# A change to a kernel

A Trainium2 kernel in raw Bass. Each change is traced through the code before it is run; then its result is given, and at the end why.

## The inputs

From the reference program:

~~~python
kernel_name = 'mk_seq_preln_d1_jaxref_r4_6a69b6'
~~~

The reference program's inputs, by name, type and shape:

~~~text
L0_attn_x: float32 [2, 1024, 512]
L0_attn_w_qkv: float32 [512, 1536]
L0_attn_w_out: float32 [512, 512]
L0_attn_decay_param: float32 [16]
L0_ffn_gate_w: float32 [512, 8]
L0_ffn_w_gate: float32 [8, 512, 352]
L0_ffn_w_up: float32 [8, 512, 352]
L0_ffn_w_down: float32 [8, 352, 512]
L0_ffn_sw_gate: float32 [512, 704]
L0_ffn_sw_up: float32 [512, 704]
L0_ffn_sw_down: float32 [704, 512]
~~~

## The kernel

This version passes the check below. Parts that the changes do not touch are left out, as marked.

~~~python
from contextlib import ExitStack
import concourse.bass as bass
from concourse import mybir
P = 128
F32 = mybir.dt.float32
F32R = mybir.dt.float32r
F16 = mybir.dt.float16
BF16 = mybir.dt.bfloat16
I32 = mybir.dt.int32
U32 = mybir.dt.uint32
ALU = mybir.AluOpType
ACT = mybir.ActivationFunctionType
# ... lines 13 to 18 left out
def preln_decay_attention_moe(nc, x, w_qkv, w_out, decay, gate_w, w_gate, w_up, w_down,
                              sw_gate, sw_up, sw_down, out):
    B, S, D = x.shape
    T = B * S
    HEADS = decay.shape[0]
    DH = D // HEADS
    E, _, F = w_gate.shape
    KC = D // P
    NT = T // P
    BLK = 512
    TPB = BLK // P
    NB = T // BLK
    BPS = S // BLK
    HALVES = sw_gate.shape[1] // F
    assert HALVES == 2 and NT % 4 == 0 and D == BLK
# ... lines 34 to 43 stand in the diff
    PAIRS = E // 2
    SIDE = JOBS // PAIRS
    PAIR_AT = 5
    assert JOBS == 36 and PAIRS == 4
    is_pair = lambda r: r % SIDE == PAIR_AT
    pair_of = lambda r: r // SIDE
    JW = JOBS
# ... lines 51 to 54 left out
    with ExitStack() as ctx:
        def sb(name, shape, dt=F32, stack=ctx):
            return stack.enter_context(nc.sbuf_tensor(name, shape, dt))
        def psum(name, shape, dt=F32, stack=ctx):
            return stack.enter_context(nc.psum_tensor(name, shape, dt))
        def sem(name):
            return ctx.enter_context(nc.semaphore(name))
        ident = sb("ident", [P, P])
        GU = KC * F
        DN = FC * D
# ... lines 65 to 68 left out
        squares = sb("squares", [P, DN], BF16, apart)
        apart.close()
        xg_even = sb("xg_even", [P, 2 * KC, P], F16)
# ... lines 72 to 74 left out
        SETS = E + 1
# ... lines 76 to 78 left out
        scale = sb("scale", [P, SETS, 3])
# ... lines 80 to 90 left out
        silu_scale = sb("silu_scale", [P, SETS])
        hid_scale = sb("hid_scale", [P, SETS])
        y_scale = sb("y_scale", [P, SETS])
        x_in = sb("x_in", [P, 2, D])
        xT = x_in[:, :, :].bitcast(F16).rearrange("p b (c q) -> p b c q", q=P)
# ... lines 96 to 127 left out
        whole = ExitStack()
# ... lines 129 to 138 left out
        attn.close()
        moe = ExitStack()
# ... lines 141 to 150 stand in the diff
        zeros = msb("zeros", [P, D // 8])
        iota_e = msb("iota_e", [P, E])
# ... lines 153 to 197 left out
        GROUP = 4
# ... lines 199 to 211 left out
        job_silu = msb("job_silu", [P, JW])
        job_hid = msb("job_hid", [P, JW])
# ... lines 214 to 217 left out
        RING = 5
        ring = [psum(f"ring{i}", [P, BLK], stack=pa) for i in range(RING)]
        ps_den = psum("ps_den", [P, BLK], stack=pa)
        ps_gate = psum("ps_gate", [P, 512], stack=pa)
# ... lines 222 to 233 stand in the diff
            phik_s kv_s sk_s skv_s carry_s phiq_s qk_s num_s den_mm den_max rden_s ex_mm a_s ah_s
            al_s out_mm xr0 xr1 x2_s stat2 var2 veps2 rstd2_s shift2_s norm2_s hi2_s xn2_s xg0 xg1 gw_sq_s gw_mm gw_set
# ... lines 236 to 242 stand in the diff
        chunks = range(KC)
        ps_rank, ps_acc = ps_rt[:, 0:2 * P], ps_rt[:, 2 * P:2 * P + 3 * JW]
        DOWN_DMAS = 4
        FIRST_TABLE = 5
        RANK_UNIT = 5
        LAST_TABLE = FIRST_TABLE + TOPK * NT // 4 - 1
        table_choices = lambda u: [m for m in (2 * (u - 2 * FIRST_TABLE), 2 * (u - 2 * FIRST_TABLE) + 1)
# ... lines 250 to 258 left out
        shared_done = [shared[:, at:at + raw.shape[1]].bitcast(F16) for at, raw in zip(shared_at, shared_raw)]
        assert shared_at[-1] + GAP == HALVES * EXPERT
        pieces = [(E, m // HALVES, m % HALVES, raw, done) for m, (raw, done) in enumerate(zip(shared_raw, shared_done))]
        SHARED_PIECES = len(pieces)
        pieces += [(e, kind, 0, routed_raw[:, e, at:at + n], routed_done[:, e, 2 * at:2 * (at + n)])
                   for e in range(E) for kind, (at, n) in enumerate(((GATE_AT, GU), (UP_AT, GU), (DOWN_AT, DN)))]
        NORM_UNIT = 3
# ... lines 266 to 269 left out
        norm_unit = lambda u: SHARED_PIECES + u - NORM_UNIT if NORM_UNIT <= u < NORM_UNIT + 3 * E else None
        def split_pieces(u):
            return [SHARED_PIECES + 3 * e + i for e in range(E) for i in range(3) if split_unit(e) + i == u]
        assert len(pieces) == PIECES
# ... lines 274 to 280 stand in the diff
            if m < FREE_PARTS:
                return num[:, m // KC, m % KC, :]
# ... lines 283 to 317 left out
        def bank(eng, freed_by, value):
            m = len(release)
            if m >= RING:
# ... lines 321 to 326 stand in the diff
            return [(w[:, 0:(FC - 1) * D].rearrange("p (c d) -> p c d", d=D),
# ... lines 328 to 339 left out
        def _(pe):
            def split_product(ps, pairs, ready=None):
                steps = []
# ... lines 343 to 349 left out
            def column_norms(m):
                w = pieces[m][3]
                pe.wait_ge(s["fold_s"], m + 1)
                if m:
                    pe.wait_ge(s["max_s"], m)
                if not by_columns(m):
                    pe.matmul(norms_of(m), ones_h[:, :], row_sum_h[:, m:m + 1], start=True, stop=True)\
                        .then_inc(s["norm_mm"], 1)
                    return
                n = w.shape[1] // 4
                for k in range(2):
                    ins = pe.matmul(norms_of(m), ones_h[:, :], squares[:, k * n:(k + 1) * n],
                                    start=(k == 0), stop=(k == 1))
                ins.then_inc(s["norm_mm"], 1)
# ... lines 364 to 459 left out
            def gate(t):
                if t == 0:
                    pe.wait_ge(s["gw_l_s"], 1)
                    pe.wait_ge(s["max_s"], SHARED_PIECES)
                pe.wait_ge(*tile_sem("xg", t))
                xg = xg_even if t % 2 == 0 else xg_odd
                at = 2 * E * t
                for k in chunks:
                    pe.matmul(ps_gate[:, at:at + 2 * E], xg[:, k, :], gw_hl[:, k, :], start=(k == 0), stop=False)
                for k in chunks:
                    ins = pe.matmul(ps_gate[:, at:at + E], xg[:, KC + k, :], gw_hl[:, k, 0:E], start=False,
                                    stop=(k == KC - 1))
                ins.then_inc(s["gate_mm"], 1)
            x_halves = lambda b: [xT[:, b, h * KC:(h + 1) * KC] for h in range(2)]
            def product(ps, a, w, n, start, stop, inside=None):
                steps = [(i, j, k) for k in range(n) for i, j in ((0, 0), (0, 1), (1, 0))]
                for q, (i, j, k) in enumerate(steps):
                    if q == 3 and inside is not None:
                        inside()
                    ins = pe.matmul(ps, a[i][:, k, :], w(j, k), start=(start and q == 0),
                                    stop=(stop and q == len(steps) - 1))
                return ins
            def pair_product(ps, a, ws, n, inside=None):
                steps = [(i, j, k) for k in range(n) for i, j in ((0, 0), (0, 1), (1, 0))]
                for q, (i, j, k) in enumerate(steps):
                    if q == 3 and inside is not None:
                        inside()
                    for h in range(2):
                        rows = slice(HALF * h, HALF * (h + 1))
                        ins = pe.matmul(ps[rows, :], a[i][:, k, rows], ws[h](j, k), start=(q == 0),
                                        stop=(q == len(steps) - 1), tile_position=(0, HALF * h))
                return ins
            def gate_pair(u, t, tb, ws, inside=None):
                pe.wait_ge(s[f"xin{tb}"], 8 * (t - tb) + 16)
                pe.wait_ge(s["silu_s"], u)
                pair_product(ps_g[:, 0:F], x_halves(tb), ws, KC, inside).then_inc(s["g_mm"], 1)
            def up_pair(u, tb, ws):
                pe.wait_ge(s["hid_s"], u)
                pair_product(ps_u[:, 0:F], x_halves(tb), ws, KC).then_inc(s["u_mm"], 1)
            def down_pair(u, t, ws):
# ... lines 500 to 550 stand in the diff
                        lambda j, c: part(DOWN_AT, j, c, DN, D))
            def routed_unit(r):
                return expert_parts(routed_done, pe.value_load(job_e[0:1, bass.ds(r, 1)], min_val=0, max_val=E - 1))
            def routed_pair(r):
                pe.wait_ge(s["copied"], 3 * (pair_of(r) + 1))
                return list(zip(routed_unit(r), expert_parts(copy_done, pair_of(r) % HALVES)))
            def rank_tokens():
                pe.wait_ge(s["picked_s"], 1)
                flat = picked[:, :, :].rearrange("p t e -> p (t e)")
                pe.matmul(ps_rank[:, 0:P], tri[:, :], flat, start=True, stop=True).then_inc(s["route_mm"], 1)
                pe.matmul(ps_rank[:, P:2 * P], ones[:, :], flat, start=True, stop=True).then_inc(s["route_mm"], 1)
            def table_product(m, start=False, stop=False):
                g, i = m // GROUP, m % GROUP
                pe.wait_ge(s["hot_s"], g + 1)
                pe.matmul(ps_acc[:, :], hot_p[:, g % 2, i, :], hot_j[:, g % 2, i].rearrange("p a j -> p (a j)"),
                          start=start, stop=stop).then_inc(s["route_mm"], 1)
# ... lines 567 to 625 left out
            last = (NB - 1) * TPB
# ... lines 627 to 684 stand in the diff
                    up_pair(u + 1, 1 - b, up_w)
                else:
                    gate_w, up_w = routed_unit(r + 1)[0:2]
                    gate_product(u + 1, t + 1, 1 - b, gate_w, inside=lambda: turn_hidden(u))
                    up_product(u + 1, 1 - b, up_w)
# ... lines 690 to 709 stand in the diff
            def load_x(t):
                if t >= TPB:
                    sp.wait_ge(s["xn1"], t - 3 if t < 2 * TPB + 2 else t - 1)
                sp.dma_start(x_rows(t), xf[t * P:(t + 1) * P, :]).then_inc(x_loaded(t)[0], 16)
            def load_res(t):
                if t >= 2:
                    sp.wait_ge(s["x2_s"], t - 1)
                else:
                    sp.wait_ge(s["xn1"], 2 * TPB)
                sp.dma_start(x_res[:, t % 2, :], xf[t * P:(t + 1) * P, :]).then_inc(s[f"xr{t % 2}"], 16)
            def store_tile(t):
# ... lines 721 to 723 left out
                sp.dma_start(out[t * P:(t + 1) * P, :], x2[:, t % 2, :]).then_inc(s[f"x2_out{t % 2}"], 16)
            def turn_rows(t):
                sp.wait_ge(s["xn2_s"], t + 1)
                if t == 0:
                    sp.wait_ge(s["norm_mm"], SHARED_PIECES)
                if t >= 2:
                    sp.wait_ge(s["gate_mm"], t - 1)
                sp.dma_start_transpose((xg_even if t % 2 == 0 else xg_odd)[:, :, :], xn2_hl[:, t % 2, :])\
                    .then_inc(s[f"xg{t % 2}"], 16)
                sp.dma_start(xn2_d[t * P:(t + 1) * P, :], xn2_hl[:, t % 2, :]).then_inc(s[f"xn2_out{t % 2}"], 16)
# ... lines 734 to 740 stand in the diff
            def turn_gathered(r):
# ... lines 742 to 750 stand in the diff
                    sp.wait_ge(s["w_lo"], m - 3 - EARLY_W if turn_of(m) < 6 else m - 2 - EARLY_W)
                rows = slice((m % KC) * P, (m % KC + 1) * P)
                src = w_qkv[rows, part_cols(m)] if m < QKV_PARTS else w_out[rows, :]
                sp.dma_start(raw(m), src).then_inc(raw_in(m)[0], 16)
# ... lines 755 to 758 left out
            sp.dma_start(gw[:, :, :], gate_w.rearrange("(k p) e -> p k e", p=P)).then_inc(s["gw_in"], 16)
# ... lines 760 to 763 left out
            def load_shared(at, src, done):
                sp.dma_start(shared[:, GAP + HALVES * at:GAP + HALVES * (at + GU)]
                             .rearrange("p (k f) -> p k f", f=HALVES * F),
# ... lines 767 to 777 stand in the diff
            load_part(QKV_PARTS + 1)
            load_shared(UP_AT, sw_up, "shared_u")
            load_part(QKV_PARTS + 2)
            sp.wait_ge(s["over_0"], 1)
            sp.wait_ge(s["w_lo"], QKV_PARTS - EARLY_W)
# ... lines 783 to 785 left out
            for n in range(NB + 2):
# ... lines 787 to 812 left out
                elif n:
                    for j in (0, 1):
# ... lines 815 to 823 stand in the diff
            sp.wait_ge(s["yo_half"], 16 * PAIRS)
            for q in range(2):
                sp.wait_ge(s[f"yo{q}"], 16 * ((NT + JOBS - 1 - q) // 2 + 1))
        @block.gpsimd
        def _(pool):
            step = [0]
            def const(ins):
                step[0] += 1
                ins.then_inc(s["cst_a"], 1)
# ... lines 833 to 911 left out
            pool.nop().then_inc(s["cst_b"], 1)
# ... lines 913 to 919 stand in the diff
                pool.wait_ge(s["xn2_out0"], 8 * NT)
                pool.wait_ge(s["xn2_out1"], 8 * NT)
                if r >= 2:
                    pool.wait_ge(s[f"xin{b}"], 8 * (NT + r - b))
# ... lines 924 to 965 left out
        def _(act):
# ... lines 967 to 985 left out
            def hi_a(n, c):
                i = n * KC + c
                act.wait_ge(s["a_s"], i + 1)
                if n:
                    act.wait_ge(s["out_mm"], n * TPB)
                act.copy(at_h[:, c, :], num[:, n % 2, c, :]).then_inc(s["ah_s"], 1)
# ... lines 992 to 1004 left out
            def rows_2(t):
# ... lines 1006 to 1015 left out
                act.copy(xn2_hl[:, t % 2, 0:D], xn2[:, :]).then_inc(s["hi2_s"], 1)
            def square(m):
                x, kind, h, w, done = pieces[m]
                if m < SHARED_PIECES:
# ... lines 1020 to 1026 stand in the diff
                if m:
                    act.wait_ge(s["norm_mm"], m)
# ... lines 1029 to 1033 left out
            def upper(m):
                x, kind, h, w, done = pieces[m]
# ... lines 1036 to 1052 left out
            act.activation(dec[:, :], dec[:, :], ACT.Exp, scale=-1.0).then_inc(s["dec_e"], 1)
            act.wait_ge(s["gw_in"], 16)
# ... lines 1055 to 1073 stand in the diff
                    hi_w(QKV_PARTS + i)
                if 0 <= i - NORM_STEP < SHARED_PIECES:
# ... lines 1076 to 1078 left out
            for n in blocks:
# ... lines 1080 to 1116 left out
                next_x(hi_x, 3)
                phi_parts(n, 3, 1)
# ... lines 1119 to 1151 stand in the diff
                        load_expert(act, e)
                for m in split_pieces(u):
                    upper(m)
                if norm_unit(u) is not None:
                    square(norm_unit(u))
# ... lines 1157 to 1169 stand in the diff
            job_step(JOBS - 2, 0, ahead=1)
            job_step(JOBS - 1, 1, ahead=0)
        @block.vector
        def _(dve):
            loc = [0]
            def link(ins):
                loc[0] += 1
                ins.then_inc(s["d_route"], 1)
# ... lines 1178 to 1250 left out
                dve.tensor_scalar(den[:, :], ps_den[:, :], DEN_EPS, None, ALU.max).then_inc(s["den_max"], 1)
# ... lines 1252 to 1285 left out
            def residual_stats(t):
                b = t % 2
                dve.wait_ge(s["x2_s"], t + 1)
# ... lines 1289 to 1293 left out
                residual_stats(t)
            def lo_2(t):
# ... lines 1296 to 1323 stand in the diff
                setn[0] += 1
                ins.then_inc(s["d_set"], 1)
                dve.wait_ge(s["d_set"], setn[0])
            def fold(m):
                half = pieces[m][3].shape[1] // 2
# ... lines 1329 to 1334 left out
            def column_max(m):
                x, kind, h, w, done = pieces[m]
# ... lines 1337 to 1357 left out
            def split(m):
                x, kind, h, w, done = pieces[m]
                n = w.shape[1]
                dve.wait_ge(s["upper_s"], m + 1)
                dve.scalar_tensor_tensor(out=done[:, n:2 * n], in0=w, scalar=scale[:, x, kind:kind + 1],
                                         in1=done[:, 0:n], op0=ALU.mult, op1=ALU.subtract).then_inc(s["split_s"], 1)
# ... lines 1364 to 1403 left out
            for n in blocks:
# ... lines 1405 to 1463 left out
                if n < NB - 1:
# ... lines 1465 to 1478 stand in the diff
            divide_chunk(NB - 1, 3)
# ... lines 1480 to 1482 left out
            lo_2(t + 2)
# ... lines 1484 to 1499 stand in the diff
                both = ps_gate[:, 0:NT * 2 * E].rearrange("p (t e) -> p t e", e=2 * E)
# ... lines 1501 to 1514 left out
            def best_two():
                for t in range(NT):
                    ins = dve.max(top[:, t, :], score[:, t, :])
# ... lines 1518 to 1631 left out
            def of_jobs(out_ap, values, done):
# ... lines 1633 to 1635 left out
                dve.tensor_reduce(out_ap[:, :], past[:, 0:JW], AX_X, ALU.add).then_inc(s["tables_s"], 1)
                dve.wait_ge(s["tables_s"], done)
            def job_weights():
# ... lines 1639 to 1648 stand in the diff
                       RANK_UNIT: first_slots, 6: slots, 7: places, 8: lambda: experts(job_ef, whole_no, jobs_end),
                       9: lambda: (experts(job_el, left_no, left_end), job_experts()), 11: job_waits,
                       2 * LAST_TABLE + 2: tables, 2 * LAST_TABLE + 3: job_masks,
                       HALVES * NT - 4: lambda: of_jobs(job_silu, silu_scale, 2),
# ... lines 1653 to 1663 stand in the diff
                    column_max(norm_unit(u - 1))
                for e in range(E):
# ... lines 1666 to 1668 left out
                    split(m)
                if norm_unit(u) is not None:
# ... lines 1671 to 1681 stand in the diff
                dve.tensor_copy(copy_done[:, d % HALVES, part], routed_done[:, e, part]).then_inc(s["copied"], 1)
# ... lines 1683 to 1689 stand in the diff
            job_step(JOBS - 2, 0, ahead=1)
            job_step(JOBS - 1, 1, ahead=0)
_INS = ['L0_attn_x', 'L0_attn_w_qkv', 'L0_attn_w_out', 'L0_attn_decay_param', 'L0_ffn_gate_w', 'L0_ffn_w_gate',
        'L0_ffn_w_up', 'L0_ffn_w_down', 'L0_ffn_sw_gate', 'L0_ffn_sw_up', 'L0_ffn_sw_down']
def kernel(**inputs):
# ... lines 1695 to 1704 left out
    B, S, D = inputs['L0_attn_x'].shape
# ... lines 1706 to 1709 left out
~~~

## The check

Each version is built for the chip and then run in the instruction-level simulator with its race detector on. The run must end, and the outputs must be finite and agree with the reference within bounds. A version can fail by a data race, a semaphore race, a deadlock, NaN or inf, wrong values, a read of memory that it has not written, or a refusal by the build. The simulator fills memory that was never written with NaN and refuses most reads of bytes that still belong to an earlier tile.

## Change 1, to the kernel above

~~~diff
--- before.py
+++ after.py
@@ -34,10 +34,13 @@
     FC = (F + P - 1) // P
     FCOL = [P * c for c in range(FC - 1)] + [F - P]
     OVER = P * FC - F
-    SHARED_F = (P * FC, HALVES * F - P * FC)
-    SHARED_AT = (0, P * FC)
-    TWIN = P // 2
-    assert SHARED_F[1] == P * (FC - 1) + TWIN
+    WHOLE = HALVES * F // P
+    REST = HALVES * F - P * WHOLE
+    assert REST == P // 2
+    STEPS = WHOLE + 1
+    SBLOCKS = NT // 2
+    SHARED_STEPS = STEPS * SBLOCKS
+    SBLK = 2 * P
     TOPK = 2
     HALF = P // 2
     JOBS = ((TOPK * T + E * (HALF - 1)) // HALF + 1) // 2
@@ -141,10 +144,18 @@
         msb = lambda name, shape, dt=F32: sb(name, shape, dt, moe)
         logits = msb("logits", [P, NT, E])
         x_job = msb("x_job", [P, 2, 2 * D], F16)
-        silu = msb("silu", [P, SHARED_F[0]])
-        hid = msb("hid", [P, SHARED_F[0]])
-        hidT = msb("hidT", [P, 2, FC, P], F16)
-        y_job = msb("y_job", [P, 2, D])
+        SHARED_SILU = SBLK
+        SHARED_HID = 2 * SBLK * WHOLE + 2 * P
+        work = msb("work", [P, D + SHARED_SILU + SHARED_HID // 2])
+        y_job = work[:, 0:2 * D].rearrange("p (b d) -> p b d", b=2)
+        silu = work[:, 2 * D:2 * D + F]
+        hid = work[:, 2 * D + F:2 * D + 2 * F]
+        hidT = work[:, 2 * D + 2 * F:2 * D + 2 * F + FC * P].bitcast(F16).rearrange("p (h c q) -> p h c q", h=2, c=FC)
+        assert 2 * D + 2 * F + FC * P <= D + SHARED_SILU + SHARED_HID // 2
+        silu_sh = work[:, D:D + SHARED_SILU]
+        hid_sh = work[:, D + SHARED_SILU:D + SHARED_SILU + SHARED_HID // 2].bitcast(F16)
+        hid_whole = hid_sh[:, 0:2 * SBLK * WHOLE].rearrange("p (c h q) -> p c h q", c=WHOLE, h=2)
+        hid_rest = hid_sh[:, 2 * SBLK * WHOLE:SHARED_HID].rearrange("p (h q) -> p h q", h=2)
         routed = msb("routed", [P, GAP + E * EXPERT])
         tri = msb("tri", [P, P])
         ones = msb("ones", [P, P])
@@ -222,12 +233,12 @@
         pa.close()
         pm = ExitStack()
         turn_h = psum("turn_h", [P, 4, P], stack=pm)
-        psum("ps_free", [P, 512], stack=pm)
+        ps_y2 = psum("ps_y2", [P, 512], stack=pm)
         ps_y = psum("ps_y", [P, D], stack=pm)
         ps_u = psum("ps_u", [P, 512], stack=pm)
         ps_rt = psum("ps_rt", [P, 512], stack=pm)
         ps_g = psum("ps_g", [P, 512], stack=pm)
-        ps_norm = psum("ps_norm", [P, 512], stack=pm)
+        ps_u2 = psum("ps_u2", [P, 512], stack=pm)
         pm.close()
         names = """wk0 wk1 wk2 wk3 wk4 wk5 wk6 wk7 w_in0 w_in1 w_in2 w_last w_hi w_lo w_lo_e ones_s consts dec_in dec_e dec_1 dec_ok gw_in
             xl0 xl1 xs0 xs1 stat1 var1 veps1 rstd1 shift1 xn1 turned1 hi1 lo1 k_mm v_mm q_mm k_act q_act
@@ -236,7 +247,7 @@
             gw_h_s gw_l_s gate_mm logit_s x2_out0 x2_out1 xn2_out0 xn2_out1 pad_out cst_a cst_b shared_g shared_u shared_d
             over_0 w0 w1 w2 w3 w4 w5 w6 w7 square_s fold_s norm_mm max_s set_s upper_s split_s
             d_set d_route rt_exp rt_exp_in picked_s hot_s route_mm tables_s xin0 xin1 gin0
-            gin1 yo_half copied g_mm u_mm silu_s hid_s turned_h hidTh_s hidT_s hidT_rest hid_twin y_mm y_s yo0 yo1""".split()
+            gin1 yo_half copied g_mm u_mm silu_s hid_s turned_h hidTh_s hidT_s y_mm y_s yo0 yo1""".split()
         s = {n: sem(n) for n in names}
         block = ctx.enter_context(nc.Block())
         blocks = range(NB)
@@ -274,7 +285,7 @@
         by_columns = lambda m: pieces[m][1] == 0
         def norms_of(m):
             n = pieces[m][3].shape[1] // 4 if by_columns(m) else 1
-            return ps_gate[:, P:P + n] if m < SHARED_PIECES else ps_norm[:, 0:n]
+            return ps_gate[:, P:P + n] if m < SHARED_PIECES else turn_h[:, :, :].rearrange("p c q -> p (c q)")[:, 0:n]
         FREE_PARTS = 2 * KC
         turn_of = lambda m: m - FREE_PARTS - (m >= QKV_PARTS)
         def raw(m):
@@ -321,6 +332,16 @@
                 eng.wait_ge(*release[m - RING])
             release.append((s[freed_by], value))
             return ring[m % RING]
+        def step_cols(h):
+            return SBLK if h % STEPS < WHOLE else P
+        def gate_bank(h):
+            return ps_g if h < STEPS or h % STEPS % 2 == 0 else ps_gate
+        def up_bank(h):
+            return ps_u if h % STEPS % 2 == 0 else ps_u2
+        def hidden_to(h, part):
+            n, c = divmod(h, STEPS)
+            return hid_whole[:, c, part, :] if c < WHOLE else hid_rest[:, part, :]
+        y_bank = lambda t: ps_y if t % 2 == 0 else ps_y2
         tile_sem = lambda pair, t: (s[f"{pair}{t % 2}"], 16 * (t // 2 + 1))
         def down_parts(w, src):
             full = (FC - 1) * P
@@ -500,51 +521,83 @@
                 pe.wait_ge(s["hidT_s"], u + 1)
                 pe.wait_ge(s["y_s"], t)
                 pair_product(ps_y[:, :], [hidT[:, h] for h in range(2)], ws, FC).then_inc(s["y_mm"], 1)
-            def gate_product(u, t, tb, w, first=False, inside=None, n=F):
+            def gate_product(u, t, tb, w, inside=None):
                 pe.wait_ge(s[f"xin{tb}"], 8 * (t - tb) + 16)
-                if not first:
-                    pe.wait_ge(s["silu_s"], u)
-                product(ps_g[:, 0:n], x_halves(tb), w, KC, True, True, inside).then_inc(s["g_mm"], 1)
-            def up_product(u, tb, w, first=False, n=F):
-                if not first:
-                    pe.wait_ge(s["hid_s"], u)
-                product(ps_u[:, 0:n], x_halves(tb), w, KC, True, True).then_inc(s["u_mm"], 1)
-            def turn_hidden(u, first=False, shared_half=None):
+                pe.wait_ge(s["silu_s"], u)
+                product(ps_g[:, 0:F], x_halves(tb), w, KC, True, True, inside).then_inc(s["g_mm"], 1)
+            def up_product(u, tb, w):
+                pe.wait_ge(s["hid_s"], u)
+                product(ps_u[:, 0:F], x_halves(tb), w, KC, True, True).then_inc(s["u_mm"], 1)
+            def turn_hidden(u):
                 pe.wait_ge(s["hid_s"], u + 1)
-                if shared_half == 1:
-                    pe.wait_ge(s["hid_twin"], u // 2 + 1)
-                if not first:
-                    pe.wait_ge(s["hidT_s"], u)
+                pe.wait_ge(s["hidT_s"], u)
                 for c, col in enumerate(FCOL):
-                    part = hid[:, col:col + P]
-                    if shared_half is not None:
-                        part = hid[:, c * P:(c + 1) * P]
-                    ins = pe.transpose(turn_h[:, c, :], part, ident[:, :])
+                    ins = pe.transpose(turn_h[:, c, :], hid[:, col:col + P], ident[:, :])
                 ins.then_inc(s["turned_h"], 1)
-            def down_product(u, t, w, start, stop, first=False, twin=False):
+            def down_product(u, t, w):
                 pe.wait_ge(s["hidT_s"], u + 1)
-                if start and not first:
-                    pe.wait_ge(s["y_s"], t)
-                if twin:
-                    pe.wait_ge(s["hidT_rest"], t + 1)
-                    product(ps_y[:, :], [hidT[:, h] for h in range(2)], w, FC - 1, start, False)
-                    for j in range(2):
-                        ins = pe.matmul(ps_y[:, :], hidT[:, 0, FC - 1, :], w(j, FC - 1), start=False, stop=(stop and j == 1))
-                    ins.then_inc(s["y_mm"], 1)
-                    return
-                ins = product(ps_y[:, :], [hidT[:, h] for h in range(2)], w, FC, start, stop)
-                if stop:
-                    ins.then_inc(s["y_mm"], 1)
+                pe.wait_ge(s["y_s"], t)
+                product(ps_y[:, :], [hidT[:, h] for h in range(2)], w, FC, True, True).then_inc(s["y_mm"], 1)
             halfword = lambda w, j, n, at, m: w[:, j * n + at:j * n + at + m]
-            def shared_gu(kind, half):
-                def chunk(j, k):
-                    at = (k % 2) * HALVES * F + SHARED_AT[half]
-                    return halfword(shared_done[HALVES * kind + k // 2], j, GU, at, SHARED_F[half])
-                return chunk
-            def shared_unit(half):
-                return shared_gu(0, half), shared_gu(1, half)
-            def shared_down(half):
-                return lambda j, c: halfword(shared_done[HALVES * 2 + half], j, DN, c * D, D)
+            PARTS_OF = ((0, 0), (0, 1), (1, 0))
+            def shared_product(ps, h, kind):
+                c = h % STEPS
+                steps = [(i, j, k) for k in chunks for i, j in PARTS_OF]
+                for q, (i, j, k) in enumerate(steps):
+                    w = halfword(shared_done[HALVES * kind + k // 2], j, GU, (k % 2) * HALVES * F + c * P,
+                                 P if c < WHOLE else REST)
+                    first, last = q == 0, q == len(steps) - 1
+                    if c < WHOLE:
+                        ins = pe.matmul(ps[:, 0:SBLK].rearrange("p (b q) -> p b q", b=2), w, xT[:, :, i * KC + k, :],
+                                        start=first, stop=last)
+                    else:
+                        for b in range(2):
+                            ins = pe.matmul(ps[REST * b:REST * (b + 1), 0:P], w, xT[:, b, i * KC + k, :],
+                                            start=first, stop=last, tile_position=(0, REST * b))
+                return ins
+            def shared_gate(h):
+                n, c = divmod(h, STEPS)
+                if c == 0:
+                    for b in range(2):
+                        pe.wait_ge(s[f"xin{b}"], 16 * (n + 1))
+                if 0 < h <= STEPS:
+                    pe.wait_ge(s["silu_s"], h)
+                elif h > STEPS:
+                    pe.wait_ge(s["silu_s"], h - 1)
+                if h == STEPS + 1:
+                    pe.wait_ge(s["rt_exp_in"], 1)
+                shared_product(gate_bank(h), h, 0).then_inc(s["g_mm"], 1)
+            def shared_up(h):
+                if h == 1:
+                    pe.wait_ge(s["den_max"], NB)
+                if h >= 2:
+                    pe.wait_ge(s["hidT_s"], h - 1)
+                shared_product(up_bank(h), h, 1).then_inc(s["u_mm"], 1)
+            def shared_down(n, between=None):
+                def w(j, c, rows=slice(0, P)):
+                    done = shared_done[HALVES * 2 + c // FC]
+                    return done[rows, j * DN + c % FC * D:j * DN + (c % FC + 1) * D]
+                for b in range(2):
+                    t = 2 * n + b
+                    if t >= 2:
+                        pe.wait_ge(s["y_s"], t - 1)
+                    else:
+                        pe.wait_ge(s["x2_s"], last + 2 * b + 2)
+                    for c in range(WHOLE):
+                        if b == 1 and c == FC and between is not None:
+                            between()
+                        pe.wait_ge(s["hidT_s"], STEPS * n + c + 1)
+                        for i, j in PARTS_OF:
+                            pe.matmul(y_bank(t)[:, :], hid_whole[:, c, i, b * P:(b + 1) * P], w(j, c),
+                                      start=(c == 0 and i == 0 and j == 0), stop=False)
+                pe.wait_ge(s["hidT_s"], STEPS * (n + 1))
+                for i, j in PARTS_OF:
+                    for b in range(2):
+                        rows = slice(REST * b, REST * (b + 1))
+                        ins = pe.matmul(y_bank(b)[:, :], hid_rest[rows, i, :], w(j, WHOLE, rows), start=False,
+                                        stop=(i == 1), tile_position=(REST * b, 0))
+                        if i == 1:
+                            ins.then_inc(s["y_mm"], 1)
             def expert_parts(done, e):
                 part = lambda at, j, k, n, m: done[:, e, 2 * at + j * n + k * m:2 * at + j * n + (k + 1) * m]
                 return (lambda j, k: part(GATE_AT, j, k, GU, F), lambda j, k: part(UP_AT, j, k, GU, F),
@@ -627,58 +680,61 @@
             sum_heads(NB - 1, KC - 1)
             pe.wait_ge(s["split_s"], SHARED_PIECES)
             pe.wait_ge(*release[ring_use(4)])
-            gate_w, up_w = shared_unit(0)
-            gate_product(0, 0, 0, gate_w, True, n=SHARED_F[0])
+            shared_gate(0)
             pe.wait_ge(*release[ring_use(2)])
-            up_product(0, 0, up_w, True, n=SHARED_F[0])
+            shared_up(0)
+            shared_gate(1)
             gate(before_last)
             expand(NB - 1)
-            gate_w, up_w = shared_unit(1)
-            gate_product(1, 0, 0, gate_w, n=SHARED_F[1])
-            up_product(1, 0, up_w, n=SHARED_F[1])
+            shared_up(1)
+            shared_gate(2)
             gate(before_last + 1)
             output(NB - 1, 0)
             output(NB - 1, 1)
-            pe.wait_ge(s["x2_s"], last + 1)
-            turn_hidden(0, True, shared_half=0)
             output(NB - 1, 2)
             gate(before_last + 2)
             output(NB - 1, 3)
             gate(before_last + 3)
-            pe.wait_ge(s["x2_s"], last + 2)
-            down_product(0, 0, shared_down(0), True, False, True)
-            for u in range(1, HALVES * NT):
-                t, half = u // 2, u % 2
-                t_next = (u + 1) // 2
-                n = F
-                if u + 1 < HALVES * NT:
-                    gate_w, up_w = shared_unit(1 - half)
-                    n = SHARED_F[1 - half]
-                else:
-                    pe.wait_ge(s["split_s"], len(pieces) - 1)
-                    pe.wait_ge(s["tables_s"], 1)
-                    gate_w, up_w = routed_unit(0)[0:2]
-                gate_product(u + 1, t_next, t_next % 2, gate_w, inside=lambda: turn_hidden(u, shared_half=half), n=n)
-                up_product(u + 1, t_next % 2, up_w, n=n)
-                if u == 1:
-                    gate(last)
-                if u == 2:
-                    gate(last + 2)
-                    gate(last + 3)
-                if norm_unit(u - 1) is not None:
-                    column_norms(norm_unit(u - 1))
-                if u == RANK_UNIT:
-                    rank_tokens()
-                for m in table_choices(u - 1):
-                    table_product(m, start=m == 0, stop=m == TOPK * NT - 1)
-                down_product(u, t, shared_down(half), half == 0, half == 1, t == 0, twin=half == 1)
-                if u == 1:
-                    gate(last + 1)
+            shared_up(2)
+            shared_gate(3)
+            shared_up(3)
+            for u in range(2, HALVES * NT):
+                n, p = u // 4, u % 4
+                def beside():
+                    if u == 3:
+                        gate(last + 2)
+                        gate(last + 3)
+                    if norm_unit(u - 1) is not None:
+                        column_norms(norm_unit(u - 1))
+                    if u == RANK_UNIT:
+                        rank_tokens()
+                    for m in table_choices(u - 1):
+                        table_product(m, start=m == 0, stop=m == TOPK * NT - 1)
+                if p == 3:
+                    shared_down(n, beside)
+                    continue
+                for h in (STEPS * n + 2 * p, STEPS * n + 2 * p + 1):
+                    shared_gate(h)
+                    shared_up(h)
+                    if u == 2:
+                        gate(last + h - 2 * p)
+                beside()
+            pe.wait_ge(s["split_s"], len(pieces) - 1)
+            pe.wait_ge(s["tables_s"], 1)
+            gate_w, up_w = routed_unit(0)[0:2]
+            gate_product(SHARED_STEPS, NT, 0, gate_w)
+            pe.wait_ge(s["hidT_s"], SHARED_STEPS)
+            up_product(SHARED_STEPS, 0, up_w)
             def job_step(r, b, ahead=2, pair=False, next_pair=False):
-                u = HALVES * NT + r
+                u = SHARED_STEPS + r
                 t = NT + r
                 if ahead == 0:
                     turn_hidden(u)
+                elif ahead == 3:
+                    gate_w, up_w = routed_unit(r + 1)[0:2]
+                    gate_product(u + 1, t + 1, 1 - b, gate_w)
+                    turn_hidden(u)
+                    up_product(u + 1, 1 - b, up_w)
                 elif next_pair:
                     gate_w, up_w = routed_pair(r + 1)[0:2]
                     gate_pair(u + 1, t + 1, 1 - b, gate_w, inside=lambda: turn_hidden(u))
@@ -690,20 +746,20 @@
                 if pair:
                     down_pair(u, t, routed_pair(r)[2])
                 else:
-                    down_product(u, t, routed_unit(r)[2], True, True)
+                    down_product(u, t, routed_unit(r)[2])
             pe.wait_ge(s["split_s"], len(pieces))
             r = 0
             while r < JOBS:
                 alike = 0
                 while r + alike < JOBS - 1 and not is_pair(r + alike) and not is_pair(r + alike + 1):
                     alike += 1
-                if r % 2 == 0 and alike >= 2:
+                if r > 0 and r % 2 == 0 and alike >= 2:
                     with pe.Fori(r // 2, (r + alike) // 2) as i:
                         job_step(2 * i, 0)
                         job_step(2 * i + 1, 1)
                     r = (r + alike) // 2 * 2
                 else:
-                    job_step(r, r % 2, 2 if r < JOBS - 1 else 0, is_pair(r), r + 1 < JOBS and is_pair(r + 1))
+                    job_step(r, r % 2, 3 if r == 0 else 2 if r < JOBS - 1 else 0, is_pair(r), r + 1 < JOBS and is_pair(r + 1))
                     r += 1
         @block.sync
         def _(sp):
@@ -734,7 +790,7 @@
             def turn_tile(t):
                 sp.wait_ge(*tile_sem("xn2_out", t))
                 if t >= 2:
-                    sp.wait_ge(s["u_mm"], HALVES * (t - 1))
+                    sp.wait_ge(s["u_mm"], STEPS * (t // 2))
                 else:
                     sp.wait_ge(s["xn1"], NT)
                 sp.dma_start_transpose(xT[:, t % 2], xn2_d[t * P:(t + 1) * P, :]).then_inc(s[f"xin{t % 2}"], 16)
@@ -742,9 +798,9 @@
                 b = r % 2
                 sp.wait_ge(s[f"gin{b}"], 8 * (r - b) + 16)
                 if r < 2:
-                    sp.wait_ge(s["u_mm"], HALVES * (NT - 1 + r))
+                    sp.wait_ge(s["u_mm"], SHARED_STEPS)
                 else:
-                    sp.wait_ge(s["u_mm"], HALVES * NT + r - 1)
+                    sp.wait_ge(s["u_mm"], SHARED_STEPS + r - 1)
                 sp.dma_start_transpose(xT[:, b], x_job[:, b, :]).then_inc(s[f"xin{b}"], 16)
             def load_part(m):
                 if m >= QKV_PARTS:
@@ -767,11 +823,11 @@
                              src.rearrange("(k p) f -> p k f", p=P)).then_inc(s[done], 16)
             def load_shared_down(h):
                 w = shared_raw[HALVES * 2 + h]
-                at, n = SHARED_AT[h], SHARED_F[h] // P
+                at, n = h * P * FC, (FC, WHOLE - FC)[h]
                 parts = [(w[:, 0:n * D].rearrange("p (c d) -> p c d", d=D),
                           sw_down[at:at + n * P, :].rearrange("(c p) d -> p c d", p=P))]
                 if h == 1:
-                    parts += [(w[TWIN * i:TWIN * (i + 1), n * D:DN], sw_down[at + n * P:HALVES * F, :]) for i in range(2)]
+                    parts += [(w[REST * i:REST * (i + 1), n * D:DN], sw_down[at + n * P:HALVES * F, :]) for i in range(2)]
                 for dst, src in parts:
                     sp.dma_start(dst, src).then_inc(s["shared_d"], 16)
             load_shared(GATE_AT, sw_gate, "shared_g")
@@ -815,9 +871,7 @@
                         if n < NB:
                             store_tile((n - 1) * TPB + j)
                             turn_rows((n - 1) * TPB + j)
-                if n == NB:
-                    turn_tile(2)
-            for t in range(3, NT):
+            for t in range(2, NT):
                 turn_tile(t)
             for r in range(JOBS):
                 turn_gathered(r)
@@ -913,7 +967,7 @@
             pool.memset(routed_raw[0:OVER, 2:E, DOWN_AT + (FC - 1) * D:EXPERT], 0.0).then_inc(s["over_0"], 1)
             def add_shared(t):
                 pool.wait_ge(s["y_s"], t + 1)
-                pool.dma_start(out[t * P:(t + 1) * P, :], y_job[:, t % 2, :], accum_op=ALU.add)\
+                pool.dma_start(out[t * P:(t + 1) * P, :], y_job[:, 0, :], accum_op=ALU.add)\
                     .then_inc(s[f"yo{t % 2}"], 16)
             def gather(r):
                 b = r % 2
@@ -1020,7 +1074,9 @@
                     act.wait_ge(*((s["shared_g"], 16), (s["shared_u"], 16), (s["shared_d"], 16 * DOWN_DMAS))[kind])
                 if m == 0:
                     act.wait_ge(s["over_0"], 1)
-                elif x < E and kind == 0:
+                if m == SHARED_PIECES:
+                    act.wait_ge(s["gate_mm"], NT)
+                if x < E and kind == 0:
                     act.wait_ge(s[f"w{x}"], 16 * 4)
                 elif x <= 1 and kind == 2:
                     act.wait_ge(s["over_0"], 2 + x)
@@ -1055,19 +1111,28 @@
             def hi_gate():
                 act.wait_ge(s["gw_set"], 5)
                 act.activation(gw_hl[:, :, 0:E], gw[:, :, :], ACT.Copy, scale=gw_scale[:, 0:1]).then_inc(s["gw_h_s"], 1)
-            def gate_silu(u, by, first=False, n=F):
+            def shared_silu(h):
+                act.wait_ge(s["g_mm"], h + 1)
+                if h:
+                    act.wait_ge(s["hid_s"], h)
+                n = step_cols(h)
+                act.activation(silu_sh[:, 0:n], gate_bank(h)[:, 0:n], ACT.Silu, scale=silu_scale[:, E:E + 1])\
+                    .then_inc(s["silu_s"], 1)
+            def shared_upper(h):
+                act.wait_ge(s["hid_s"], h + 1)
+                act.copy(hidden_to(h, 0), up_bank(h)[:, 0:step_cols(h)]).then_inc(s["hidTh_s"], 1)
+            def gate_silu(u, by):
                 act.wait_ge(s["g_mm"], u + 1)
-                if not first:
-                    act.wait_ge(s["hid_s"], u)
-                act.activation(silu[:, 0:n], ps_g[:, 0:n], ACT.Silu, scale=by).then_inc(s["silu_s"], 1)
-            def upper_hidT(u, first=False):
-                act.wait_ge(s["turned_h"], u + 1)
+                act.wait_ge(s["hid_s"], u)
+                act.activation(silu[:, :], ps_g[:, 0:F], ACT.Silu, scale=by).then_inc(s["silu_s"], 1)
+            def upper_hidT(r):
+                act.wait_ge(s["turned_h"], r + 1)
                 act.copy(hidT[:, 0], turn_h[:, 0:FC, :]).then_inc(s["hidTh_s"], 1)
-            def move_y(t, b, first=False):
+            def move_y(t):
                 act.wait_ge(s["y_mm"], t + 1)
-                if not first:
-                    act.wait_ge(s[f"yo{b}"], 8 * (t - b))
-                act.activation(y_job[:, b, :], ps_y[:, :], ACT.Copy, scale=y_scale[:, E:E + 1])\
+                if t:
+                    act.wait_ge(*tile_sem("yo", t - 1))
+                act.activation(y_job[:, 0, :], y_bank(t)[:, :], ACT.Copy, scale=y_scale[:, E:E + 1])\
                     .then_inc(s["y_s"], 1)
             def piece_step(i):
                 if i < KC:
@@ -1119,33 +1184,30 @@
                 carry_states(n, 3)
                 piece_step(n * KC + 3)
                 rows_before(1, 1)
-            shared_by = silu_scale[:, E:E + 1]
             before_last = (NB - 2) * TPB
             last = (NB - 1) * TPB
-            gate_silu(0, shared_by, True, n=SHARED_F[0])
-            hi_a(NB - 1, 0)
-            hi_a(NB - 1, 1)
-            gate_silu(1, shared_by, n=SHARED_F[1])
-            hi_a(NB - 1, 2)
-            hi_a(NB - 1, 3)
+            shared_silu(0)
+            shared_silu(1)
+            for c in chunks:
+                hi_a(NB - 1, c)
             rows_2(before_last + 2)
             rows_2(before_last + 3)
-            upper_hidT(0)
+            shared_upper(0)
             rows_2(last)
+            shared_silu(2)
+            shared_upper(1)
             rows_2(last + 1)
             rows_2(last + 2)
-            gate_silu(2, shared_by, n=SHARED_F[0])
-            upper_hidT(1)
+            shared_upper(2)
+            shared_silu(3)
             rows_2(last + 3)
-            move_y(0, 0, first=True)
+            shared_upper(3)
             for u in range(2, HALVES * NT):
-                t, half = u // 2, u % 2
-                upper_hidT(u)
-                if u + 1 < HALVES * NT:
-                    gate_silu(u + 1, shared_by, n=SHARED_F[1 - half])
-                else:
-                    act.wait_ge(s["tables_s"], 2)
-                    gate_silu(u + 1, job_silu[:, 0:1])
+                n, p = u // 4, u % 4
+                if p < 3:
+                    for h in (STEPS * n + 2 * p, STEPS * n + 2 * p + 1):
+                        shared_silu(h)
+                        shared_upper(h)
                 for e in range(2, E):
                     if u == 3 * e - 1:
                         act.wait_ge(s["over_0"], 4)
@@ -1157,13 +1219,17 @@
                 if u == 3:
                     act.wait_ge(s["rt_exp_in"], 1)
                     act.activation(tab_a[:, :, :], tab_a[:, :, :], ACT.Exp).then_inc(s["rt_exp"], 1)
-                if half == 1:
-                    move_y(t, t % 2, first=t < 2)
+                if p == 3:
+                    move_y(2 * n)
+                if p == 0:
+                    move_y(2 * n - 1)
+            act.wait_ge(s["tables_s"], 2)
+            gate_silu(SHARED_STEPS, job_silu[:, 0:1])
+            move_y(NT - 1)
             def job_step(r, b, ahead=2):
-                u = HALVES * NT + r
-                upper_hidT(u)
+                upper_hidT(r)
                 if ahead >= 1:
-                    gate_silu(u + 1, job_silu[:, bass.ds(r + 1, 1)])
+                    gate_silu(SHARED_STEPS + r + 1, job_silu[:, bass.ds(r + 1, 1)])
             with act.Fori(0, JOBS // 2 - 1) as i:
                 job_step(2 * i, 0)
                 job_step(2 * i + 1, 1)
@@ -1296,28 +1362,26 @@
                 dve.wait_ge(s["hi2_s"], t + 1)
                 hl = xn2_hl[:, t % 2, :]
                 dve.tensor_tensor(hl[:, D:2 * D], xn2[:, :], hl[:, 0:D], ALU.subtract).then_inc(s["xn2_s"], 1)
-            def rest_hidT(u, twin=False):
+            def shared_hidden(h):
+                dve.wait_ge(s["silu_s"], h + 1)
+                dve.wait_ge(s["u_mm"], h + 1)
+                n = step_cols(h)
+                up = up_bank(h)[:, 0:n]
+                dve.scalar_tensor_tensor(out=up, in0=up, scalar=hid_scale[:, E:E + 1], in1=silu_sh[:, 0:n],
+                                         op0=ALU.mult, op1=ALU.mult).then_inc(s["hid_s"], 1)
+            def shared_rest(h):
+                dve.wait_ge(s["hidTh_s"], h + 1)
+                dve.tensor_tensor(hidden_to(h, 1), up_bank(h)[:, 0:step_cols(h)], hidden_to(h, 0), ALU.subtract)\
+                    .then_inc(s["hidT_s"], 1)
+            def rest_hidT(u):
                 dve.wait_ge(s["hidTh_s"], u + 1)
-                if twin:
-                    whole, last = slice(0, FC - 1), hidT[TWIN:P, 0, FC - 1]
-                    dve.tensor_tensor(hidT[:, 1, whole], turn_h[:, whole, :], hidT[:, 0, whole], ALU.subtract)\
-                        .then_inc(s["hidT_rest"], 1)
-                    dve.tensor_tensor(last, turn_h[TWIN:P, FC - 1, :], last, ALU.subtract).then_inc(s["hidT_s"], 1)
-                    return
                 dve.tensor_tensor(hidT[:, 1], turn_h[:, 0:FC, :], hidT[:, 0], ALU.subtract).then_inc(s["hidT_s"], 1)
-            def hidden(u, by, first=False, n=F):
+            def hidden(u, r, by):
                 dve.wait_ge(s["silu_s"], u + 1)
                 dve.wait_ge(s["u_mm"], u + 1)
-                if not first:
-                    dve.wait_ge(s["turned_h"], u)
-                if n == SHARED_F[1]:
-                    at = n - TWIN
-                    twice = lambda ap: ap.unsqueeze(1).broadcast_to([P, 2, TWIN])
-                    dve.scalar_tensor_tensor(out=hid[:, at:at + 2 * TWIN].rearrange("p (i n) -> p i n", i=2),
-                                             in0=twice(ps_u[:, at:n]), scalar=by, in1=twice(silu[:, at:n]),
-                                             op0=ALU.mult, op1=ALU.mult).then_inc(s["hid_twin"], 1)
-                    n = at
-                dve.scalar_tensor_tensor(out=hid[:, 0:n], in0=ps_u[:, 0:n], scalar=by, in1=silu[:, 0:n],
+                if r is not None:
+                    dve.wait_ge(s["turned_h"], r)
+                dve.scalar_tensor_tensor(out=hid[:, :], in0=ps_u[:, 0:F], scalar=by, in1=silu[:, :],
                                          op0=ALU.mult, op1=ALU.mult).then_inc(s["hid_s"], 1)
             setn = [0]
             def set_link(ins):
@@ -1465,14 +1529,13 @@
                     tile_before(residual, 2)
                 tile_before(lo_2, 1)
             t = (NB - 2) * TPB
-            shared_by = hid_scale[:, E:E + 1]
             denominators(NB - 1)
             residual_sum(t + 2)
             residual_sum(t + 3)
+            shared_hidden(0)
             divide_chunk(NB - 1, 0)
             residual_stats(t + 2)
             divide_chunk(NB - 1, 1)
-            hidden(0, shared_by, True, n=SHARED_F[0])
             lo_a_chunk(NB - 1, 0)
             divide_chunk(NB - 1, 2)
             lo_a_chunk(NB - 1, 1)
@@ -1484,16 +1547,19 @@
             residual(t + 4)
             lo_2(t + 3)
             residual(t + 5)
-            hidden(1, shared_by, n=SHARED_F[1])
-            rest_hidT(0)
+            shared_hidden(1)
+            shared_rest(0)
             lo_2(t + 4)
             residual(t + 6)
+            shared_rest(1)
             lo_2(t + 5)
             residual(t + 7)
+            shared_hidden(2)
             lo_2(t + 6)
-            rest_hidT(1, twin=True)
+            shared_rest(2)
             lo_2(t + 7)
-            hidden(2, shared_by, n=SHARED_F[0])
+            shared_hidden(3)
+            shared_rest(3)
             wide = lambda ap: ap.unsqueeze(2).broadcast_to([P, NT, E])
             def softmax_in():
                 dve.wait_ge(s["gate_mm"], NT)
@@ -1639,10 +1705,12 @@
                 of_jobs(job_y, y_scale, 4)
                 dve.tensor_tensor(job_y[:, :], job_y[:, :], job_w[:, :], ALU.mult).then_inc(s["tables_s"], 1)
                 dve.wait_ge(s["tables_s"], 5)
-            def weigh_y(r, b):
+            def weigh_y(r, b, first=False):
                 t = NT + r
                 dve.wait_ge(s["y_mm"], t + 1)
                 dve.wait_ge(s[f"yo{b}"], 8 * (t - b))
+                if first:
+                    dve.wait_ge(*tile_sem("yo", NT - 1))
                 dve.tensor_scalar(y_job[:, b, :], ps_y[:, :], job_y[:, bass.ds(r, 1)], None, ALU.mult)\
                     .then_inc(s["y_s"], 1)
             routing = {2: softmax_in, 3: lambda: (softmax_out(), best_two()), 4: lambda: (best_experts(), picks()),
@@ -1653,11 +1721,11 @@
                        HALVES * NT - 3: lambda: of_jobs(job_hid, hid_scale, 3),
                        HALVES * NT - 2: job_weights}
             for u in range(2, HALVES * NT):
-                rest_hidT(u, twin=u % 2 == 1)
-                if u + 1 < HALVES * NT:
-                    hidden(u + 1, shared_by, n=SHARED_F[1 - u % 2])
-                else:
-                    hidden(u + 1, job_hid[:, 0:1])
+                n, p = u // 4, u % 4
+                if p < 3:
+                    for h in (STEPS * n + 2 * p, STEPS * n + 2 * p + 1):
+                        shared_hidden(h)
+                        shared_rest(h)
                 if 2 * FIRST_TABLE <= u <= 2 * LAST_TABLE and u % 2 == 0:
                     one_hots(u // 2 - FIRST_TABLE)
                 if norm_unit(u - 1) is not None:
@@ -1671,11 +1739,12 @@
                     fold(norm_unit(u))
                 if u in routing:
                     routing[u]()
+            hidden(SHARED_STEPS, None, job_hid[:, 0:1])
             def job_step(r, b, ahead=2):
-                rest_hidT(HALVES * NT + r)
+                rest_hidT(SHARED_STEPS + r)
                 if ahead >= 1:
-                    hidden(HALVES * NT + r + 1, job_hid[:, bass.ds(r + 1, 1)])
-                weigh_y(r, b)
+                    hidden(SHARED_STEPS + r + 1, r + 1, job_hid[:, bass.ds(r + 1, 1)])
+                weigh_y(r, b, ahead == 3)
             def copy_expert(d, i):
                 e = dve.value_load(job_e[0:1, JW + d:JW + d + 1], min_val=0, max_val=E - 1)
                 part = slice(*(2 * GATE_AT, 2 * UP_AT, 2 * DOWN_AT, 2 * EXPERT)[i:i + 2])
@@ -1683,7 +1752,7 @@
             dve.wait_ge(s["split_s"], len(pieces))
             for side in range(PAIRS):
                 for b in range(3):
-                    job_step(SIDE * side + b, (SIDE * side + b) % 2)
+                    job_step(SIDE * side + b, (SIDE * side + b) % 2, 3 if side == b == 0 else 2)
                     copy_expert(side, b)
                 for r in range(SIDE * side + 3, min(SIDE * (side + 1), JOBS - 2)):
                     job_step(r, r % 2)
~~~

### Trace

1. Hunks, in order.
- Constants: `SHARED_F`, `TWIN` give way to `WHOLE`, `REST`, `STEPS`, `SBLOCKS`, `SHARED_STEPS`, `SBLK`.
- SBUF: `silu`, `hid`, `hidT`, `y_job` become views of one tensor `work`, which also holds `silu_sh` and `hid_sh`.
- PSUM: `ps_free` becomes `ps_y2`, `ps_norm` becomes `ps_u2`; later norms go to `turn_h`. Semaphores `hidT_rest`, `hid_twin` go.
- PE: `shared_product/gate/up/down` form the hidden state already transposed, two token tiles at a time; the routed start is rewritten.
- SP: waits on `u_mm` rescaled, `turn_tile(2)` moved. Pool: `add_shared` reads `y_job[:, 0]`.
- ACT and DVE: `shared_silu/upper/hidden/rest`, `move_y`, a `gate_mm` wait in `square`, and renumbered routed waits.

2. Sizes. `JOBS == 36` with E=8 gives T=2048, NT=16, NB=4. D=512, KC=4, and F=352 with FC=3 satisfies the old assert. Then 2F=704, WHOLE=5, REST=64, STEPS=6, SHARED_STEPS=48. `SHARED_HID` = 2560+256 = 2816, so `work` is 512+256+1408 = 2176 words, 8704 bytes. The old four were 1536+1536+1536+4096 = 8704. The inner assert is 2112 <= 2176. No growth.

3. Banks. Is each new bank free at its first write? `ps_u2`, in the place of `ps_norm`, is first written by `shared_up(1)` after `den_max >= NB`, which looks like the release of `ps_den`. `ps_y` waits `x2_s >= last+2`, `ps_y2` waits `last+4`, the last residual. `turn_h` is first written by a norm at u=4, after `shared_down(0)` has waited `last+4`. The allocation before `RING` is left out, so the exact overlay is not shown; these waits fit one.

4. Gate banks. h=0..6 use `ps_g`, each waiting `silu_s >= h`. h=7 takes `ps_gate`, which still held the logits: `rt_exp_in >= 1` covers it, provided that follows the logit read in `softmax_in` (lines left out). h=8 returns to `ps_g`, prior user h=6, wait `silu_s >= 7`. Up: h waits `hidT_s >= h-1`, set when `shared_rest(h-2)` has read the same bank. Both alternations hold.

5. Tail order, looking for a cycle. PE: gate0, up0, gate1 (silu 1), expand, up1, gate2 (silu 2), outputs, up2 (hidT 1), gate3 (silu 3), up3 (hidT 2). DVE does hidden0 before `divide_chunk(NB-1, 0)`; it needs silu0 and up0, both issued before `expand`. ACT silu1 needs `hid_s` 1, then the `hi_a` calls. DVE hidden1 after `residual(13)` needs up1 and silu1; rest0 needs upper0, which ACT does before `rows_2(12)`. rest1 needs upper1, after silu2 (g_mm 3, hid 2): all available. `lo_2(14)`, rest2, `lo_2(15)`, hidden3, rest3 meet their partners. `turn_rows(15)` needs `gate_mm >= 14`; `gate(last + h - 2 * p)` at u=2 does tiles 12 and 13. No cycle there.

6. `softmax_in` at DVE u=2 waits `gate_mm >= 16`. PE does gates 14 and 15 in `beside` at b==1, c==3 of `shared_down(0)`. Up to then it needs `hidT_s` 5, and rest5 precedes `softmax_in` on DVE. ACT u=3 `square` waits `gate_mm >= NT`, which keeps `squares`, allocated over the place of `xg_even`, off live gate operands; PE needs nothing from ACT u=3 for that.

7. Middle trip, n=1: u=4 h=6,7; u=5 h=8,9; u=6 h=10,11; u=7 down. `hid_whole` has one copy. Can upper6 overwrite chunk 0 under `shared_down(0)`? upper6 follows `hid_s` 7, which follows `u_mm` 7, issued after all of down 0; the Trainium skill's tensor engine page has matmuls completing in program order. `xT` is refilled by `turn_tile(2)` after `u_mm >= 6`. The norm at u waits for folds from u-1, so `beside` in the middle of a down closes too.

8. Down operands. c=0..2 read piece 4, c=3,4 read piece 5; the rest is at column 2*512, filled by two 64-row DMAs; DOWN_DMAS is 1+1+2 = 4. For b, rows 64b..64b+63 hold tile b's last 64 features, matched by the weight rows and `tile_position=(REST * b, 0)`. Do two row tiles hit one bank? The PSUM page warns of that collision; here row tile 0 writes `ps_y` and row tile 64 writes `ps_y2`, so banks differ. `start` comes once per bank, at c=0. Only (1,0) sets `stop` and increments `y_mm`, once per tile. The gate rest writes column tiles 0 and 64 with `start` once per column tile, f16 operands into fp32 PSUM.

9. DVE operands: `shared_hidden` has one PSUM input and one SBUF, fp32 in place; `shared_rest` likewise writes f16 to SBUF. `silu_sh` is rewritten only after `hid_s >= h`.

10. `move_y`: single buffer `y_job[:, 0]`, waiting `yo` of t-1, for t=15 yo0 >= 128 (eight even tiles). PE t=2n+1 needs `y_s >= 2n`, given by `move_y(2n-1)` at u=4n. The buffer's one DMA at a time keeps the counts unambiguous.

11. Routed start. `gate_product(48)` needs xin0 >= 144, hence gather 0. Could Pool hold gather 0 behind `add_shared(15)`, whose `move_y(15)` follows `gate_silu(48)` on ACT? The old PE also issued the first routed gate before the last shared down, so gather 0 already had to precede `add_shared(15)`. Pool's loop is left out, but that order is forced. `move_y(14)` comes at u=31, before silu 48.

12. Views in `work`: silu (1024..1376) and hid (1376..1728) lie over hidden chunks 1 to 3; they are written after `g_mm`/`u_mm` 49, past down 7. hidT lies over chunks 3, 4 and the rest; it follows `turned_h`. `y_job[:, 1]` covers `silu_sh` and chunk 0, first written at r=1. `weigh_y(0, first)` waits yo1 >= 128 for tile 15. `turned_h` restarts at r: `upper_hidT(r)` r+1, hidden(r+1) waits r+1. The `hidTh_s`, `hidT_s` counts go 48 to 49. PE r=0 takes ahead 3, r=1 single, then Fori over 2 and 3, then 4 with `next_pair`: every job once.

13. One open point: `work` reuses attention storage, and `silu_sh` at word 512 is written by the first ACT tail step, earlier than the old `hid` there; upper0 writes word 768 before the outputs need end. Which attention tensor lay there is in left-out lines, so no fault can be stated.

14. Weighing: no printed line yields a certain fault. The riskiest new access is hidden chunk reuse, closed by `dve.wait_ge(s["u_mm"], h + 1)`; the residual risk is a race through the aliasing of step 13. The forecast is a pass.

Verdict before the run: it passes the check (chance of passing: 71 in 100).

### Result

The version passed the check. It also gave the right result on a Trainium2 chip.

## Why change 1 passed

A near version failed with a data race:

~~~text
RaceCondition: Single-core race (core 0)
WRITE(squares) without proper synchronization with prior op WRITE(xg_even) that updates xg0 to 128, but this WRITE only waited on xg0 >= 112. The prior op is SDMA packets on HWDGE queue of SP (qSPDynamicHW) engines 0,1,2,3,4,5,6,7,8,9,10,11,12,13,14,15 (#100 on engine 0).
Prior Instruction I-8503 :  SP DmaTransposeAnt wait:S[gate_mm]>=13 out=[dt.float16@xg_even_set:[[1024, 128], [128, 8], [1, 128]]] in=[dt.float16@xn2_hl_set:[[2048, 128], [1, 1024]]] tile_src_rows=16 tile_src_cols=128  update:S[xg0]+=16
[cut]
~~~

From that version to this one:

~~~diff
--- before.py
+++ after.py
@@ -1075,5 +1075,7 @@
                 if m == 0:
                     act.wait_ge(s["over_0"], 1)
-                elif x < E and kind == 0:
+                if m == SHARED_PIECES:
+                    act.wait_ge(s["gate_mm"], NT)
+                if x < E and kind == 0:
                     act.wait_ge(s[f"w{x}"], 16 * 4)
                 elif x <= 1 and kind == 2:
~~~

The change comes closest to breaking at `squares`. It is allocated on `apart`, and `apart.close()` comes just before `xg_even` is allocated. `turn_rows(14)` writes `xg_even` by a transposing DMA that brings `xg0` to 128, and `gate(14)` then reads it. ACT's first routed `square`, at u=3, writes the same bytes.

In the kernel before the change, `upper_hidT(3)` stood ahead of that `square`. It waited `turned_h` 4, from a `turn_hidden` that PE issued after `gate(last + 2)` and `gate(last + 3)`. The new ACT loop runs no `shared_upper` when p is 3, and PE does those two gates at u=3 inside `shared_down(0, beside)`. ACT's `rt_exp_in` wait stands after the `square`.

The line that keeps it right is `act.wait_ge(s["gate_mm"], NT)`. `gate_mm` 16 includes `gate(14)`, which waited `xg0` 128. Without that line the near version stopped with exactly this pair: WRITE(`squares`) against WRITE(`xg_even`), ordered only to `xg0 >= 112`, which is tile 12. The rule, from the message, is that a write over an earlier tensor's SBUF bytes needs a wait or an explicit drain covering the last update of those bytes. The near version's behaviour on a chip was not run.

The trace in hindsight. The forecast was right. Step 6 decided it: it found the `squares` overlay on `xg_even` and closed it with `gate_mm >= NT`, though it spoke of gate operands while the message names the DMA's write. The last step ranked hidden chunk reuse as riskiest; the near run shows the sharper place was step 6's.

One detail is false. Step 4: "h=0..6 use `ps_g`, each waiting `silu_s >= h`"; the code has `if 0 < h <= STEPS`, so only 1 to 6 wait there, and h=0 relies on `release[ring_use(4)]`. The other counts recompute.

Steps 3, 4, 11 and 13 rested partly on left-out lines: bank overlay, the logit read, Pool's loop, attention storage. The pass reports no fault there for this run.

To carry over. When a loop is rescheduled and a per-step wait disappears from an engine, check every buffer that engine writes over another tensor's bytes, and find the wait that now covers that tensor's last DMA write and read.
